# A change to a kernel

A Trainium2 kernel in raw Bass. Each change is traced through the code before it is run; then its result is given, and at the end why.

## The inputs

The reference program's inputs, by name, type and shape:

~~~text
x: float32 [6250, 256]
src: int32 [106250]
dst: int32 [106250]
L0_gnn_W1a: float32 [256, 256]
L0_gnn_b1a: float32 [256]
L0_gnn_W1b: float32 [256, 256]
L0_gnn_b1b: float32 [256]
L0_gnn_g1: float32 [256]
L0_gnn_be1: float32 [256]
L0_gnn_W2a: float32 [256, 256]
L0_gnn_b2a: float32 [256]
L0_gnn_W2b: float32 [256, 256]
L0_gnn_b2b: float32 [256]
L0_gnn_g2: float32 [256]
L0_gnn_be2: float32 [256]
L0_gnn_W3a: float32 [256, 256]
L0_gnn_b3a: float32 [256]
L0_gnn_W3b: float32 [256, 256]
L0_gnn_b3b: float32 [256]
L0_gnn_g3: float32 [256]
L0_gnn_be3: float32 [256]
L0_ffn_gate_w: float32 [256, 8]
L0_ffn_gate_b: float32 [8]
L0_ffn_w1: float32 [8, 256, 1024]
L0_ffn_b1: float32 [8, 1024]
L0_ffn_w2: float32 [8, 1024, 256]
L0_ffn_b2: float32 [8, 256]
~~~

## The kernel

This version passes the check below. Parts that the changes do not touch are left out, as marked.

~~~python
from contextlib import ExitStack
import numpy as np
import concourse.bass as bass
from concourse import mybir
F32 = mybir.dt.float32
F32R = mybir.dt.float32r
I32 = mybir.dt.int32
ALU = mybir.AluOpType
ACT = mybir.ActivationFunctionType
AX = mybir.AxisListType
P = 128
N = 6250
D = 256
HALVES = D // P
E_GNN = 106250
LAYERS = 3
EPS = 1e-5
TILES = -(-N // P)
NPAD = TILES * P
TAIL = N - (TILES - 1) * P
BATCH = 7
BATCHES = TILES // BATCH
SPLIT = BATCHES - 2
ROUTED = ((0, SPLIT * BATCH), (SPLIT * BATCH, TILES))
PAIRS = (BATCH + 1) // 2
CHUNKS = 4
GE = CHUNKS * P
GROUPS = -(-E_GNN // GE)
HALF_GROUPS = 4
SLOTS = HALF_GROUPS * CHUNKS
LOOPS = GROUPS // (2 * HALF_GROUPS)
HID_AT, OUT_AT, TURN_AT, KEEP_AT, ROWS_AT = 1, 3, 5, 4, 6
GROWS = GROUPS // 2
LAST_E = E_GNN - (GROUPS - 1) * GE
NODES_B = 2 * P
LAG = 3
FRONT = LAG * NODES_B
BLOCKS = LOOPS + 2
COLS = FRONT + NPAD + P
ARENA = TILES * (D + 2)
EXPERTS = 8
FF = 1024
FC = FF // P
CAP = -(-5 * N // (4 * EXPERTS))
CT = -(-CAP // P)
CAPP = CT * P
HALF_T = -(-CT // 2)
LAST_M = -(-(CAP - (CT - 1) * P) // 32) * 32
HALF_COLS = (HALF_T * P, (CT - HALF_T - 1) * P + LAST_M)
FINISH_AT = (1, 4, 8)
W_AT = 1
RPAIRS = CT // 2
ROW = D + 2
NO_SLOT = EXPERTS * CAPP
NEG_INF = float("-inf")
SLOW_STEPS = 2 + TILES * 6
assert TILES % BATCH == 0 and GROUPS % (2 * HALF_GROUPS) == 0
assert FRONT + N == (BLOCKS - 1) * NODES_B + TAIL
assert 0 < LAST_E < GE and GROWS <= P and CT % 2 == 0 and RPAIRS <= 4 and HALF_T * P <= 512
def gnn_moe_program(nc, t, out):
    with ExitStack() as ctx:
        def sb(name, shape, dt=F32):
            return ctx.enter_context(nc.sbuf_tensor(name, shape, dt))
        def sem(name):
            return ctx.enter_context(nc.semaphore(name))
        h_dram = [nc.dram_tensor(f"h_dram{i}", (FRONT + NPAD, D), F32, kind="Internal").ap() for i in range(LAYERS)]
        dispatch_dram = nc.dram_tensor("dispatch_dram", (EXPERTS * CAPP, ROW), F32, kind="Internal").ap()
        x_dram = nc.dram_tensor("x_dram", (NPAD, D), F32, kind="Internal").ap()
# ... lines 69 to 74 left out
        arena = sb("arena", [P, ARENA])
        tokens = arena[:, 0:TILES * ROW].rearrange("p (t d) -> p t d", d=ROW)
        at = 0
        def carve(words):
            nonlocal at
            at += words
            assert at <= ARENA
            return arena[:, at - words:at]
# ... lines 83 to 85 left out
        def carve_prep(dt=F32):
            return carve(2 * GE).bitcast(dt).rearrange("p (q e) -> p q e", q=2)
# ... lines 88 to 115 left out
        PARAMS = 1 + LAYERS * 6 + 2
        CONSTS = 14
        NVEC = VEC0 + LAYERS * 4 * HALVES
        vec_rows = arena[0:NVEC, ARENA - P:]
        assert prep0 + COLS <= ARENA - P and at <= ARENA - P
        vecs = sb("vecs", [P, NVEC])
# ... lines 122 to 132 left out
        ln_w = sb("ln_w", [P, 10, BATCH])
        TE = TILES * EXPERTS
        tok_i = sb("tok_i", [P, TILES], I32)
        exp_i = sb("exp_i", [P, TE], I32)
        route = sb("route", [P, 12, TILES])
        queued = sb("queued", [P, EXPERTS])
        scatter_idx = sb("scatter_idx", [P, TILES], I32)
        numbers = sb("numbers", [P, 2, CT], I32)
        weights = sb("weights", [P, 2, CT])
        W = HALVES * FF
        HM = 2 * FC * HALF_T * P
        agg_flat = agg[:, :, :].rearrange("p m n -> p (m n)")
        w_exp = agg_flat[:, 0:4 * W].rearrange("p (w o n) -> p w o n", w=2, o=2)
        at_bufT, at_y = 4 * W, 4 * W + 2 * HALVES * CAPP
        def as_parts(name, shape, at_byte):
            return nc.alloc_sbuf_tensor_at(name, shape, F32R, offset=at_byte)
        w_parts = as_parts("w_parts", [P, 2, 2, W], at_agg)
        bufT_parts = as_parts("bufT_parts", [P, 2, HALVES, CAPP], at_agg + 4 * at_bufT)
        hmid_parts = [as_parts(f"hmid_parts{n}", [P, 2, FC, HALF_T * P], at) for n, at in enumerate((at_x, at_arena))]
        y_out = agg_flat[:, at_y:at_y + CT * D].rearrange("p (c d) -> p c d", c=CT)
        hmid = [flat[:, 0:HM].rearrange("p (o f n) -> p o f n", o=2, f=FC) for flat in (x_flat, arena)]
# ... lines 154 to 159 left out
        def pair_tiles(p):
            return range(2 * p, min(2 * p + 2, BATCH))
        def tok_slot(p, n):
            q = p % 3
            assert FRONT >= 6 * P
            at = agg[:, q, 0:4 * P].rearrange("p (c w) -> p c w", w=D) if q < 2 else agg[:, :, 4 * P:6 * P]
            return at[:, 0:n, :]
        def pair_before(i, p):
            return PAIRS * i + (PAIRS if p == 0 else PAIRS + 1 if p == 3 else p + 1)
        nm_flat = nm[:, :, :].rearrange("p a b -> p (a b)")
        fm_flat = fm[:, :, :, :].rearrange("p a m b -> p (a m b)")
        def route_place(part, k):
            lo, hi = ROUTED[part]
            n = (hi - lo) * EXPERTS
            if part == 0:
                assert 7 * EXPERTS <= P
                return agg[:, 0, FRONT + k * n:FRONT + (k + 1) * n]
            return (nm_flat, fm_flat)[k // 4][:, k % 4 * n:(k % 4 + 1) * n]
        bank = [ctx.enter_context(nc.psum_tensor(f"bank{i}", [P, 512], F32)) for i in range(8)]
# ... lines 179 to 197 left out
        X_TILES = (range(0, 4), range(4, BATCH))
# ... lines 199 to 229 left out
        routed = sem("routed")
# ... lines 231 to 235 left out
        w_lo = [sem(f"w_lo{w}") for w in range(2)]
        b2_in = [sem(f"b2_in{i}") for i in range(2)]
        buf_in = [sem(f"buf_in{i}") for i in range(2)]
        bufT_turned = sem("bufT_turned")
        bufT_hi = sem("bufT_hi")
        bufT_copied = sem("bufT_copied")
        numbered = sem("numbered")
        f_summed = sem("f_summed")
        f_read = sem("f_read")
        f_split = sem("f_split")
        y_summed = sem("y_summed")
        y_added = sem("y_added")
        y_weighted = sem("y_weighted")
        fix = sem("fix")
        y_done = sem("y_done")
        y_cleared = sem("y_cleared")
        x_saved = sem("x_saved")
        xrow_in = [sem(f"xrow_in{c}") for c in range(CT)]
        out_prefilled = sem("out_prefilled")
        result_out = [sem(f"result_out{c}") for c in range(CT)]
        def gate(eng, semaphore, value):
            eng.wait_ge(semaphore, value)
            eng.sem_inc(gate_passed, 1)
        def queue_no(i, s):
            return (i, 1) if s == 0 else (i + 1, 0)
        def wgt(layer, which, k, m):
            return w_gnn[:, layer, which, k, m * P:(m + 1) * P]
        def vec(layer, which, m):
            c = VEC0 + (layer * 4 + which) * HALVES + m
            return vecs[:, c:c + 1]
        def places(is_short):
            if is_short:
                return short[0], short[1], nm[:, 2:3, :], bank[0:3]
            return hid, u_stage, nm[:, 0:2, :], bank[4:7]
        def x_into_agg(eng, copy, which, i):
            for j in X_TILES[which]:
                gate(eng, x_turned, i * BATCH + j + 1)
                copy(agg[:, :, bass.ds(FRONT + (i * BATCH + j) * P, P)],
                     bank[j][:, 0:D].rearrange("p (m n) -> p m n", m=HALVES)).then_inc(x_in_agg[which], 1)
        block = ctx.enter_context(nc.Block())
        @block.sync
        def _(sp):
            sp.wait_ge(cleared, 2)
            for flat, dst in ((t["dst"], dst_i), (t["src"], src_i)):
                sp.dma_start(dst[0:GROWS, 0, :],
                             flat[0:GROWS * GE].rearrange("(p e) -> p e", e=GE)).then_inc(edges_in, 16)
                sp.dma_start(dst[0:GROWS - 1, 1, :],
                             flat[GROWS * GE:(GROUPS - 1) * GE].rearrange("(p e) -> p e", e=GE)).then_inc(edges_in, 16)
                sp.dma_start(dst[GROWS - 1:GROWS, 1, 0:LAST_E],
                             flat[(GROUPS - 1) * GE:E_GNN].rearrange("(p e) -> p e", p=1)).then_inc(edges_in, 16)
            sp.wait_ge(cleared, 3)
            for i in range(BATCHES):
# ... lines 288 to 294 left out
            with sp.Fori(0, BATCHES) as i:
                for j in range(BATCH):
                    sp.wait_ge(x_normed, i * BATCH + j + 1)
                    sp.dma_start(h_dram[0][bass.ds(FRONT + (i * BATCH + j) * P, P), :], nm[:, j, :]).then_inc(stored[j], 16)
            def store_block(layer, i):
                sp.wait_ge(u_read, layer * BLOCKS + i + 2)
                sp.dma_start(h_dram[layer + 1][bass.ds(i * NODES_B, NODES_B), :].rearrange("(c p) d -> p c d", p=P),
                             places(False)[2]).then_inc(stored[0], 16)
            for layer in range(LAYERS - 1):
# ... lines 304 to 311 left out
                sp.dma_start(h_dram[layer + 1][(BLOCKS - 1) * NODES_B:(BLOCKS - 1) * NODES_B + P, :],
                             places(True)[2].rearrange("p c d -> p (c d)")).then_inc(stored[1], 16)
            def keep_batch(i, whole):
                gate(sp, h_read, i * PAIRS + 2 * PAIRS)
                here = bass.ds(i * BATCH * P, BATCH * P)
                batch = x_sb[:, bass.ds(i * BATCH, BATCH), :]
                sp.dma_start(x_dram[here, :].rearrange("(t p) d -> p t d", p=P), batch).then_inc(x_saved, 16)
                if whole:
                    sp.dma_start(out[here, :].rearrange("(t p) d -> p t d", p=P), batch).then_inc(out_prefilled, 16)
                for j in range(BATCH):
                    sp.wait_ge(tok_normed, i * BATCH + j + 1)
                    sp.dma_start(tokens[:, bass.ds(i * BATCH + j, 1), 0:D], nm[:, j:j + 1, :]).then_inc(tok_kept[j], 16)
# ... lines 324 to 330 left out
            def load_weights(w, e):
                src = t["L0_ffn_w1" if w == 0 else "L0_ffn_w2"]
                src = src[bass.ds(e, 1)] if not isinstance(e, int) else src[e:e + 1]
                c = HALVES if w == 0 else FC
                sp.dma_start(w_exp[:, w, 1, :].rearrange("p (c n) -> p c n", c=c),
                             src.rearrange("o (c p) n -> (o p) c n", p=P)).then_inc(w_in[w], 16)
            def load_b2(e, s):
                src = t["L0_ffn_b2"][bass.ds(e, 1), :] if not isinstance(e, int) else t["L0_ffn_b2"][e:e + 1, :]
                sp.dma_start(b2_rows[:, s], src.rearrange("o d -> (o d)").partition_broadcast(P)).then_inc(b2_in[s], 16)
            def load_buf(e, s):
                sp.dma_start(buf[:, s], dispatch_dram[bass.ds(e * CAPP, CAPP), :].rearrange(
                    "(c p) d -> p c d", p=P)).then_inc(buf_in[s], 16)
# ... lines 343 to 373 left out
        def _(pool):
# ... lines 375 to 429 left out
            for part, (lo, hi) in enumerate(ROUTED):
                pool.wait_ge(routed, part + 1)
                for j in range(BATCH):
                    pool.wait_ge(tok_kept[j], 16 * (hi // BATCH + 1))
# ... lines 434 to 441 left out
            def serve(i, s):
                e = 2 * i + s
                gate(pool, numbered, 2 * (e + 1))
                for c in range(CT):
                    if not (isinstance(e, int) and e == 0):
                        gate(pool, result_out[c], 16 * e)
                    pool.indirect_dma_start(
                        xrows[:, c, :], None, x_dram,
                        bass.IndirectOffsetOnAxis(ap=numbers[:, s, c:c + 1], axis=0)).then_inc(xrow_in[c], 16)
                for c in range(CT):
                    if c % 2 == 0:
                        gate(pool, y_done, e * RPAIRS + c // 2 + 1)
                    pool.indirect_dma_start(
                        out, bass.IndirectOffsetOnAxis(ap=numbers[:, s, c:c + 1], axis=0), xrows[:, c, :], None,
                        bounds_check=N - 1, oob_is_err=False).then_inc(result_out[c], 16)
            serve(0, 0)
            serve(0, 1)
            with pool.Fori(1, EXPERTS // 2) as i:
                for s in range(2):
                    serve(i, s)
        @block.scalar
        def _(act):
# ... lines 464 to 479 left out
            act.sem_inc(f_read, 4)
            def layer_norm_batch(i, nth, source, slot_free, done):
                act.wait_ge(ln_var, nth * BATCHES + i + 1)
                nc.scalar.activation(ln_w[:, 6, :], ln_w[:, 5, :], ACT.Sqrt).then_inc(ln_std, 1)
                gate(act, ln_ready, nth * BATCHES + i + 1)
                for j in range(BATCH):
                    slot_free(j)
                    nc.scalar.activation(nm[:, j:j + 1, :], source[:, bass.ds(i * BATCH + j, 1), :], ACT.Identity,
                                         bias=ln_w[:, 8, j:j + 1], scale=ln_w[:, 7, j:j + 1]).then_inc(done, 1)
            layer_norm_batch(0, 0, x_sb, lambda j: None, x_normed)
            with act.Fori(1, BATCHES) as i:
                def slot_free(j):
                    gate(act, stored[j], 16 * i)
                    gate(act, x_turned, (i - 1) * BATCH + j + 1)
# ... lines 494 to 501 left out
                def mlp_hid(b, size, is_short=False):
                    to, _, _, banks = places(is_short)
                    if not is_short:
                        gate(act, out_summed, b + 1)
                    gate(act, hid_summed, b + 1)
                    for m in range(HALVES):
                        ins = nc.scalar.activation(to[:, m, 0:size], banks[0][:, m * NODES_B:m * NODES_B + size], ACT.Relu,
                                                   bias=vec(layer, 0, m))
                    ins.then_inc(hid_ready, 1)
                def mlp_u(b, size, is_short=False):
                    _, to, _, banks = places(is_short)
                    if not is_short:
                        gate(act, u_kept, b + 1)
                        if layer < LAYERS - 1:
                            gate(act, u_turned, b + 1)
                    gate(act, out_summed, b + 2)
                    for m in range(HALVES):
                        ins = nc.scalar.activation(to[:, m, 0:size], banks[1][:, m * NODES_B:m * NODES_B + size], ACT.Relu,
                                                   bias=vec(layer, 1, m))
                    ins.then_inc(u_ready, 1)
# ... lines 522 to 558 left out
            for j in range(BATCH):
                act.wait_ge(stored[j], 16 * (BATCHES + (LAYERS - 1) * (BLOCKS - 1 if j == 0 else 1 if j == 1 else 0)))
            def h_norm(i):
                for m in range(HALVES):
                    ins = nc.scalar.activation(fm[:, :, m, :],
                                               agg[:, m, bass.ds(FRONT + i * BATCH * P, BATCH * P)].rearrange("p (j n) -> p j n", n=P),
                                               ACT.Identity, bias=bn_w[:, 4, m:m + 1], scale=bn_w[:, 3, m:m + 1])
                ins.then_inc(h_normed, 1)
            def tok_norm(i):
                def slot_free(j):
                    gate(act, tok_turned, i * PAIRS + j // 2 + 1)
                    gate(act, tok_kept[j], i * 16 + 16)
                layer_norm_batch(i, 1, x_sb, slot_free, tok_normed)
            def exponentials(part):
                act.wait_ge(exp_in, part + 1)
                nc.scalar.activation(route_place(part, 2), route_place(part, 1), ACT.Exp).then_inc(exp_done, 1)
# ... lines 575 to 581 left out
            exponentials(1)
            def hi_weights(w, e):
                gate(act, w_in[w], 16 * (e + 1))
                nc.scalar.copy(w_parts[:, w, 0, :], w_exp[:, w, 1, :]).then_inc(w_hi[w], 1)
            def weigh(s, e, c):
                gate(act, y_added, e * CT + c + 1 + 2)
                nc.scalar.activation(y_out[:, c, :], y_out[:, c, :], ACT.Copy, scale=weights[:, s, c:c + 1]).then_inc(y_weighted, 1)
            def expert(i, s, last=False):
                e = 2 * i + s
                for q in range(2 * FC):
                    n, f = q // FC, q % FC
                    if q % FC == 0:
                        gate(act, y_summed, e * CT) if not (isinstance(e, int) and e == 0) else None
                    gate(act, f_summed, e * 2 * FC + q + 1)
                    cols = HALF_COLS[n]
                    bias = vecs[:, bass.ds(e * FC + f, 1)] if not isinstance(e, int) else vecs[:, e * FC + f:e * FC + f + 1]
                    nc.scalar.activation(hmid_parts[n][:, 0, f, 0:cols], bank[q % 4][:, 0:cols], ACT.Relu, bias=bias)
                    nc.scalar.activation(hmid[n][:, 1, f, 0:cols], bank[q % 4][:, 0:cols], ACT.Relu, bias=bias).then_inc(f_read, 1)
                    if q == FC - 1:
                        hi_weights(1, e)
                for c in range(CT):
                    weigh(s, e, c)
                    if c == W_AT and not last:
                        hi_weights(0, e + 1)
            hi_weights(0, 0)
            act.wait_ge(y_cleared, 1)
            with act.Fori(0, EXPERTS // 2 - 1) as i:
                for s in range(2):
                    expert(i, s)
            expert(EXPERTS // 2 - 1, 0)
            expert(EXPERTS // 2 - 1, 1, True)
        @block.tensor
        def _(pe):
# ... lines 615 to 631 left out
            pe.wait_ge(tables_ready, 2)
            def turn_tile(src, j, done):
                for m in range(HALVES):
                    ins = pe.transpose(bank[j][:, m * P:(m + 1) * P], src(m), ident[:, :])
                ins.then_inc(done, 1)
            with pe.Fori(0, BATCHES) as i:
                for j in range(BATCH):
                    which = 0 if j in X_TILES[0] else 1
                    pe.wait_ge(x_in_agg[which], i * len(X_TILES[which]) + X_TILES[which].index(j) + 1)
                    pe.sem_inc(gate_passed, 1)
                    pe.wait_ge(x_normed, i * BATCH + j + 1)
# ... lines 643 to 649 left out
            for layer in range(LAYERS):
                width = D + 1 if layer == 0 else D
                def turn_partial(par, done):
                    if layer == 0:
                        pe.transpose(bank[2 + par][0:1, D:D + P], partial[:, par, D:D + 1], ident[:, :])
                    for m in range(HALVES):
                        ins = pe.transpose(bank[2 + par][:, m * P:(m + 1) * P], partial[:, par, m * P:(m + 1) * P], ident[:, :])
                    ins.then_inc(done, 1)
                def turn_sums(g, par):
                    pe.wait_ge(partial_copied, g + 1 + 2)
                    pe.sem_inc(gate_passed, 1)
                    gate(pe, added, g + 1)
                    turn_partial(par, sums_turned)
# ... lines 663 to 676 left out
                def mlp_second(idx, size, is_short=False):
                    b = layer * BLOCKS + idx
                    from_hid, _, _, banks = places(is_short)
                    gate(pe, hid_ready, b + 2)
                    if not is_short:
                        gate(pe, u_ready, b + 1)
                    for m in range(HALVES):
                        for k in range(HALVES):
                            ins = pe.matmul(banks[1][:, m * NODES_B:m * NODES_B + size], wgt(layer, 1, k, m), from_hid[:, k, 0:size],
                                            start=(k == 0), stop=(k == HALVES - 1))
                    ins.then_inc(out_summed, 1)
                def mlp_turn(idx, size, is_short=False):
                    b = layer * BLOCKS + idx
                    _, from_u, _, banks = places(is_short)
                    if layer < LAYERS - 1:
                        gate(pe, u_ready, b + 2)
                        if not is_short:
                            gate(pe, u_read, b + 1)
                        for c in range(size // P):
                            for m in range(HALVES):
                                ins = pe.transpose(banks[2][:, c * D + m * P:c * D + (m + 1) * P],
                                                   from_u[:, m, c * P:(c + 1) * P], ident[:, :])
                        ins.then_inc(u_turned, 1)
# ... lines 700 to 751 left out
            pe.wait_ge(wa_scaled, LAYERS - 1)
            def turn_pair(p, to, src, done):
                for n, j in enumerate(pair_tiles(p)):
                    for m in range(HALVES):
                        ins = pe.transpose(to[:, n * D + m * P:n * D + (m + 1) * P], src(j, m), ident[:, :])
                ins.then_inc(done, 1)
            def h_turn(i):
                pe.wait_ge(h_normed, i + 1)
                pe.sem_inc(gate_passed, 1)
                for p in range(PAIRS):
                    gate(pe, h_read, i * PAIRS + p + 1)
                    turn_pair(p, bank[p], lambda j, m: fm[:, j, m, :], h_turned)
            def score(i, meanwhile=None):
                def scores(p):
                    pe.wait_ge(tok_copied, i * PAIRS + p + 1 + PAIRS)
                    pe.sem_inc(gate_passed, 1)
                    tiles = pair_tiles(p)
                    for n, j in enumerate(tiles):
                        for m in range(HALVES):
                            ins = pe.matmul(bank[7][:, bass.ds((i * BATCH + j) * EXPERTS, EXPERTS)],
                                            tok_slot(p, len(tiles))[:, n, m * P:(m + 1) * P], gate_w[:, m, :],
                                            start=(m == 0), stop=(m == HALVES - 1))
                    ins.then_inc(tok_scored, 1)
                def turn_tokens(p):
                    gate(pe, tok_normed, i * BATCH + pair_tiles(p)[-1] + 1)
                    gate(pe, tok_copied, pair_before(i, p))
                    turn_pair(p, bank[4 + p % 3], lambda j, m: nm[:, j, m * P:(m + 1) * P], tok_turned)
# ... lines 779 to 786 left out
            def count(part):
                pe.wait_ge(chosen, part + 1)
                lo, hi = ROUTED[part]
                n = (hi - lo) * EXPERTS
                pe.matmul(bank[4][:, 0:n], upto[:, :], route_place(part, 4), start=True, stop=True).then_inc(counted, 1)
                pe.matmul(bank[5][:, 0:n], ones[:, :], route_place(part, 4), start=True, stop=True).then_inc(counted, 1)
                pe.wait_ge(routed, part + 1)
            h_turn(0)
            h_turn(1)
# ... lines 796 to 800 left out
            count(1)
            def turn_buf(i, s, c):
                gate(pe, bufT_copied, (2 * i + s) * CT + c + 1)
                for k in range(HALVES):
                    ins = pe.transpose(bank[6 + c % 2][:, k * P:(k + 1) * P], buf[:, s, c, k * P:(k + 1) * P], ident[:, :])
                ins.then_inc(bufT_turned, 1)
            def expert(i, s, last=False):
                e = 2 * i + s
                gate(pe, w_lo[0], e + 1)
                for q in range(2 * FC):
                    n, f = q // FC, q % FC
                    cols = HALF_COLS[n]
                    if f == 0:
                        gate(pe, bufT_copied, e * CT + (CT if n else HALF_T) + 2)
                    gate(pe, f_read, e * 2 * FC + q + 1)
                    for k in range(HALVES):
                        for a, b in ((0, 0), (0, 1), (1, 0)):
                            ins = pe.matmul(bank[q % 4][:, 0:cols],
                                            w_parts[:, 0, a, k * FF + f * P:k * FF + (f + 1) * P],
                                            bufT_parts[:, b, k, n * HALF_T * P:n * HALF_T * P + cols],
                                            start=(k == 0 and a + b == 0), stop=(k == HALVES - 1 and a == 1))
                    ins.then_inc(f_summed, 1)
                gate(pe, w_lo[1], e + 1)
                if not last:
                    ni, ns = queue_no(i, s)
                    gate(pe, buf_in[ns], 16 * (ni + 1))
                for c in range(CT):
                    if not last:
                        turn_buf(ni, ns, c)
                    n, at = c // HALF_T, c % HALF_T * P
                    if at == 0:
                        gate(pe, f_split, e * 2 * FC + (n + 1) * FC)
                    m = LAST_M if c == CT - 1 else P
                    gate(pe, y_added, e * CT + c + 1)
                    for f in range(FC):
                        for a, b in ((0, 0), (0, 1), (1, 0)):
                            ins = pe.matmul(bank[4 + c % 2][0:m, 0:D], hmid_parts[n][:, a, f, at:at + m],
                                            w_parts[:, 1, b, f * D:(f + 1) * D],
                                            start=(f == 0 and a + b == 0), stop=(f == FC - 1 and a == 1))
                    ins.then_inc(y_summed, 1)
            pe.wait_ge(buf_in[0], 16)
            for c in range(CT):
                turn_buf(0, 0, c)
            with pe.Fori(0, EXPERTS // 2 - 1) as i:
                for s in range(2):
                    expert(i, s)
            expert(EXPERTS // 2 - 1, 0)
            expert(EXPERTS // 2 - 1, 1, True)
        @block.vector
        def _(dve):
            steps = 0
            def link(ins):
                nonlocal steps
                steps += 1
                ins.then_inc(prep, 1)
                dve.wait_ge(prep, steps)
            dve.sem_inc(added, 2)
            dve.sem_inc(u_kept, 1)
# ... lines 859 to 864 left out
            G = slice(0, GROWS)
# ... lines 866 to 895 left out
            LN_STEPS = BATCH + 6
            def ln_stats(nb, j, tile):
                dve.bn_stats(ln_st[:, j, :], tile).then_inc(ln_steps, 1)
            def ln_finish(nb):
# ... lines 900 to 902 left out
                gate(dve, ln_steps, s0 + BATCH)
                dve.tensor_tensor(w(0), col(1), col(4), ALU.add).then_inc(ln_steps, 1)
                dve.tensor_tensor(w(1), col(1), col(4), ALU.subtract).then_inc(ln_steps, 1)
                dve.tensor_tensor(w(2), col(2), col(5), ALU.add).then_inc(ln_steps, 1)
# ... lines 907 to 915 left out
            def x_scales(i):
                for j in range(BATCH):
                    ln_stats(i, j, x_sb[:, bass.ds(i * BATCH + j, 1), :].rearrange("p a d -> p (a d)"))
                ln_finish(i)
# ... lines 920 to 934 left out
            for layer in range(LAYERS):
                def add_window(first, par, done):
                    if layer == 0:
                        counts = deg_row[0:1, bass.ds(first, P)]
                        dve.tensor_tensor(counts, counts, bank[2 + par][0:1, D:D + P], ALU.add)
                    window = agg[:, :, bass.ds(first, P)]
                    dve.tensor_tensor(window, window, bank[2 + par][:, 0:D].rearrange("p (m n) -> p m n", m=HALVES),
                                      ALU.add).then_inc(done, 1)
                def one_hots(g, gl, par):
                    dve.wait_ge(summed, g - 2 + 1 + 4)
                    dve.tensor_tensor(onehot[:, par], iota[:, :].unsqueeze(1).to_broadcast([P, CHUNKS, P]),
                                      rel_cols[:, bass.ds(gl * CHUNKS, CHUNKS)].unsqueeze(2).to_broadcast([P, CHUNKS, P]),
                                      ALU.is_equal).then_inc(onehot_ready, 1)
                def add_sums(g, gl, par):
                    first = dve.value_load(base_row[0:1, bass.ds(gl, 1)], min_val=0, max_val=N - 1)
                    gate(dve, added, g + 2)
                    gate(dve, sums_turned, g + 1 + 2)
                    add_window(FRONT + first, par, added)
                def mlp_keep(idx, size, real, is_short=False):
                    b = layer * BLOCKS + idx
                    u = places(is_short)[1]
                    gate(dve, u_ready, b + 2)
                    for m in range(HALVES):
                        dve.bn_stats(bn_st[:, m, bass.ds(idx, 1), :].rearrange("p a s -> p (a s)"), u[:, m, 0:real])
                    dve.tensor_copy(agg[:, :, bass.ds(idx * NODES_B, size)], u[:, :, 0:size]).then_inc(u_kept, 1)
                def mlp_rows(idx, size, is_short=False):
                    b = layer * BLOCKS + idx
                    _, _, to, banks = places(is_short)
                    if layer < LAYERS - 1:
                        if is_short:
                            gate(dve, stored[1], 16 * (BATCHES + layer))
                        else:
                            gate(dve, stored[0], 16 * (BATCHES + layer * (BLOCKS - 1) + idx))
                        gate(dve, u_turned, b + 2)
                        dve.tensor_copy(to.rearrange("p c d -> p (c d)"), banks[2][:, 0:size // P * D]).then_inc(u_read, 1)
# ... lines 970 to 1025 left out
                link(dve.tensor_tensor(bn_w[:, 5, :], bn_mv[:, :, 0], bn_w[:, 3, :], ALU.mult))
                dve.tensor_tensor(bn_w[:, 4, :], beta, bn_w[:, 5, :], ALU.subtract).then_inc(bn_ready, 1)
            def add_h(i):
                for p in range(PAIRS):
                    n = len(pair_tiles(p))
                    x_pair = x_sb[:, bass.ds(i * BATCH + 2 * p, n), :].rearrange("p a d -> p (a d)")
                    gate(dve, h_turned, i * PAIRS + p + 1)
                    dve.tensor_tensor(x_pair, x_pair, bank[p][:, 0:n * D], ALU.add).then_inc(h_read, 1)
                for j in range(BATCH):
                    gate(dve, h_read, i * PAIRS + j // 2 + 1 + PAIRS)
                    ln_stats(i + BATCHES, j, x_sb[:, bass.ds(i * BATCH + j, 1), :].rearrange("p a d -> p (a d)"))
                ln_finish(i + BATCHES)
            def copy_tokens(i):
                for p in range(PAIRS):
                    n = len(pair_tiles(p))
                    gate(dve, tok_turned, i * PAIRS + p + 1 + PAIRS)
                    gate(dve, tok_scored, pair_before(i, p))
                    dve.tensor_copy(tok_slot(p, n), bank[4 + p % 3][:, 0:n * D].rearrange("p (c w) -> p c w", w=D)).then_inc(tok_copied, 1)
            def by_tile(flat):
                return flat.rearrange("p (t e) -> p t e", e=EXPERTS)
            SHIFTED_MAX, SUM, INV, PROB, CHOICE_8, CHOICE, REAL, PLACE, KEPT, SENT, ROW_S, ROW_T = range(12)
            def route_part(part):
# ... lines 1048 to 1050 left out
                def row(r):
                    return route[:, r, lo:hi]
                def wide(r):
                    return row(r).unsqueeze(2).to_broadcast([P, hi - lo, EXPERTS])
# ... lines 1055 to 1060 left out
                link(dve.tensor_reduce(row(SHIFTED_MAX), by_tile(r_a), AX.X, ALU.max))
                dve.tensor_tensor(by_tile(r_b), by_tile(r_a), wide(SHIFTED_MAX), ALU.subtract).then_inc(exp_in, 1)
                dve.wait_ge(exp_done, part + 1)
                link(dve.tensor_reduce(row(SUM), by_tile(r_c), AX.X, ALU.add))
# ... lines 1065 to 1078 left out
                for e in range(EXPERTS):
                    dve.tensor_tensor_scan(r_a[:, e:n:EXPERTS], ones[:, 0:hi - lo], r_f[:, e:n:EXPERTS], 0.0, ALU.mult, ALU.add).then_inc(scanned, 1)
                dve.wait_ge(scanned, (part + 1) * EXPERTS)
                if part == 0:
                    link(dve.tensor_copy(queued[:, :], r_a[:, n - EXPERTS:n]))
                else:
                    link(dve.tensor_tensor(by_tile(r_a), by_tile(r_a), queued[:, :].unsqueeze(1).to_broadcast([P, hi - lo, EXPERTS]), ALU.add))
                link(dve.tensor_tensor(r_a, r_a, r_f, ALU.subtract))
                link(dve.tensor_tensor(r_a, r_a, bank[4][:, 0:n], ALU.add))
                link(dve.tensor_tensor(r_a, r_a, r_e, ALU.mult))
                link(dve.tensor_reduce(row(PLACE), by_tile(r_a), AX.X, ALU.add))
                link(dve.tensor_scalar(row(KEPT), row(PLACE), float(CAP), None, ALU.is_le))
                link(dve.tensor_tensor(row(SENT), row(KEPT), row(REAL), ALU.mult))
# ... lines 1092 to 1094 left out
                link(dve.tensor_copy(tokens[:, lo:hi, D:D + 1].bitcast(I32), tok_i[:, lo:hi].unsqueeze(2)))
                dve.tensor_copy(tokens[:, lo:hi, D + 1:D + 2], row(PROB).unsqueeze(2)).then_inc(routed, 1)
            add_h(0)
            with dve.Fori(1, SPLIT + 1) as i:
# ... lines 1099 to 1104 left out
            route_part(1)
            def lo_weights(w, e):
                gate(dve, w_hi[w], e + 1)
                dve.tensor_tensor(w_parts[:, w, 1, :], w_exp[:, w, 1, :], w_parts[:, w, 0, :].bitcast(F32), ALU.subtract).then_inc(w_lo[w], 1)
            def split_buf(i, s, c):
                t_no = (2 * i + s) * CT + c + 1
                turned_tile = bank[6 + c % 2][:, 0:D].rearrange("p (k n) -> p k n", k=HALVES)
                hi, lo = (bufT_parts[:, o, :, c * P:(c + 1) * P] for o in range(2))
                gate(dve, bufT_turned, t_no)
                dve.tensor_copy(hi, turned_tile).then_inc(bufT_hi, 1)
                gate(dve, bufT_hi, t_no)
                dve.tensor_tensor(lo, turned_tile, hi.bitcast(F32), ALU.subtract).then_inc(bufT_copied, 1)
            def finish_pair(i, s, r):
                e = 2 * i + s
                y2 = y_out[:, 2 * r:2 * r + 2, :].rearrange("p c d -> p (c d)")
                x2 = xrows[:, 2 * r:2 * r + 2, :].rearrange("p c d -> p (c d)")
                step = (e * RPAIRS + r) * 3
                gate(dve, y_weighted, e * CT + 2 * r + 2)
                if isinstance(e, int) and step == 0:
                    pass
                else:
                    gate(dve, y_done, e * RPAIRS + r)
                dve.tensor_scalar(finite, y2, 0.0, 0.0, ALU.mult, ALU.is_equal)
                dve.tensor_scalar(safe, y2, 1e4, -1e4, ALU.min, ALU.max).then_inc(fix, 1)
                gate(dve, fix, step + 1)
                dve.scalar_tensor_tensor(out=safe, in0=y2, scalar=NEG_INF, in1=safe, op0=ALU.is_ge, op1=ALU.mult).then_inc(fix, 1)
                gate(dve, fix, step + 2)
                dve.copy_predicated(safe, finite, y2).then_inc(fix, 1)
                gate(dve, fix, step + 3)
                for c in (2 * r, 2 * r + 1):
                    gate(dve, xrow_in[c], 16 * (e + 1))
                dve.tensor_tensor(x2, x2, safe, ALU.add).then_inc(y_done, 1)
            def expert(i, s, first=False, last=False):
                e = 2 * i + s
                pi, ps = (i, 0) if s == 1 else (i - 1, 1)
                ni, ns = queue_no(i, s)
                for q in range(2 * FC):
                    n, f = q // FC, q % FC
                    cols = HALF_COLS[n]
                    gate(dve, f_read, e * 2 * FC + q + 1 + 4)
                    whole = hmid[n][:, 1, f, 0:cols]
                    dve.tensor_tensor(hmid_parts[n][:, 1, f, 0:cols], whole, hmid_parts[n][:, 0, f, 0:cols].bitcast(F32), ALU.subtract).then_inc(f_split, 1)
                    if q == FC - 1:
                        lo_weights(1, e)
                    if not first and q in FINISH_AT[:RPAIRS - 1]:
                        finish_pair(pi, ps, FINISH_AT.index(q) + 1)
                gate(dve, b2_in[s], 16 * (i + 1))
                for c in range(CT):
                    if not last:
                        if c == 0:
                            take_numbers(ni, ns)
                        split_buf(ni, ns, c)
                    gate(dve, y_summed, e * CT + c + 1)
                    if not first and c % 2 == 0:
                        gate(dve, y_done, (e - 1) * RPAIRS + c // 2 + 1)
                    m = LAST_M if c == CT - 1 else P
                    dve.tensor_tensor(y_out[0:m, c, :], bank[4 + c % 2][0:m, 0:D], b2_rows[0:m, s], ALU.add).then_inc(y_added, 1)
                    if c == W_AT + 1 and not last:
                        lo_weights(0, e + 1)
                    if last and c % 2 == 1 and c > 1:
                        finish_pair(i, s, c // 2 - 1)
                if not last:
                    finish_pair(i, s, 0)
            def take_numbers(i, s):
                e = 2 * i + s
                gate(dve, buf_in[s], 16 * (i + 1))
                if not (isinstance(e, int) and e < 2):
                    for c in range(CT):
                        gate(dve, result_out[c], 16 * (e - 1))
                dve.tensor_copy(numbers[:, s, :], buf[:, s, :, D:D + 1].bitcast(I32).rearrange("p c o -> p (c o)")).then_inc(numbered, 1)
                dve.tensor_copy(weights[:, s, :], buf[:, s, :, D + 1:D + 2].rearrange("p c o -> p (c o)")).then_inc(numbered, 1)
            lo_weights(0, 0)
# ... lines 1177 to 1181 left out
            expert(0, 1)
            with dve.Fori(1, EXPERTS // 2 - 1) as i:
                for s in range(2):
                    expert(i, s)
            expert(EXPERTS // 2 - 1, 0)
            expert(EXPERTS // 2 - 1, 1, last=True)
            finish_pair(EXPERTS // 2 - 1, 1, RPAIRS - 1)
_INS = ["x", "src", "dst"] + [f"L0_gnn_{n}" for l in (1, 2, 3) for n in
                              (f"W{l}a", f"b{l}a", f"W{l}b", f"b{l}b", f"g{l}", f"be{l}")] + \
       [f"L0_ffn_{n}" for n in ("gate_w", "gate_b", "w1", "b1", "w2", "b2")]
def kernel(**inputs):
    import numpy as _np
    import concourse.bacc as _bacc
# ... lines 1195 to 1198 left out
    for name in _INS:
        a = _np.ascontiguousarray(inputs[name])
        arrays[f"in_{name}_dram"] = a
        args[name] = nc.dram_tensor(f"in_{name}_dram", a.shape, _mybir.dt.from_np(a.dtype), kind="ExternalInput").ap()
    out = nc.dram_tensor("out_dram", (N, D), _mybir.dt.float32, kind="ExternalOutput").ap()
# ... lines 1204 to 1207 left out
~~~

## The check

Each version is built for the chip and then run in the instruction-level simulator with its race detector on. The run must end, and the outputs must be finite and agree with the reference within bounds. A version can fail by a data race, a semaphore race, a deadlock, NaN or inf, wrong values, a read of memory that it has not written, or a refusal by the build. The simulator fills memory that was never written with NaN and refuses most reads of bytes that still belong to an earlier tile.

## Change 1, to the kernel above

~~~diff
--- before.py
+++ after.py
@@ -47,7 +47,7 @@
 HALF_T = -(-CT // 2)
 LAST_M = -(-(CAP - (CT - 1) * P) // 32) * 32
 HALF_COLS = (HALF_T * P, (CT - HALF_T - 1) * P + LAST_M)
-FINISH_AT = (1, 4, 8)
+FINISH_AT = (1, 4)
 W_AT = 1
 RPAIRS = CT // 2
 ROW = D + 2
@@ -56,7 +56,7 @@
 SLOW_STEPS = 2 + TILES * 6
 assert TILES % BATCH == 0 and GROUPS % (2 * HALF_GROUPS) == 0
 assert FRONT + N == (BLOCKS - 1) * NODES_B + TAIL
-assert 0 < LAST_E < GE and GROWS <= P and CT % 2 == 0 and RPAIRS <= 4 and HALF_T * P <= 512
+assert 0 < LAST_E < GE and GROWS <= P and CT % 4 == 0 and HALF_T * P <= 512
 def gnn_moe_program(nc, t, out):
     with ExitStack() as ctx:
         def sb(name, shape, dt=F32):
@@ -136,6 +136,8 @@
         exp_i = sb("exp_i", [P, TE], I32)
         route = sb("route", [P, 12, TILES])
         queued = sb("queued", [P, EXPERTS])
+        second_f = sb("second_f", [1, EXPERTS])
+        second = sb("second", [1, EXPERTS], I32)
         scatter_idx = sb("scatter_idx", [P, TILES], I32)
         numbers = sb("numbers", [P, 2, CT], I32)
         weights = sb("weights", [P, 2, CT])
@@ -256,6 +258,13 @@
         def gate(eng, semaphore, value):
             eng.wait_ge(semaphore, value)
             eng.sem_inc(gate_passed, 1)
+        def has_second(eng, e):
+            return eng.value_load(second[0:1, e:e + 1] if isinstance(e, int) else second[0:1, bass.ds(e, 1)],
+                                  min_val=0, max_val=1)
+        def skip(eng, semaphore, done, steps):
+            eng.wait_ge(semaphore, done)
+            eng.sem_inc(semaphore, steps)
+        H2 = CT - HALF_T
         def queue_no(i, s):
             return (i, 1) if s == 0 else (i + 1, 0)
         def wgt(layer, which, k, m):
@@ -451,6 +460,8 @@
                 for c in range(CT):
                     if c % 2 == 0:
                         gate(pool, y_done, e * RPAIRS + c // 2 + 1)
+                    if c >= HALF_T:
+                        gate(pool, xrow_in[c], 16 * (e + 1))
                     pool.indirect_dma_start(
                         out, bass.IndirectOffsetOnAxis(ap=numbers[:, s, c:c + 1], axis=0), xrows[:, c, :], None,
                         bounds_check=N - 1, oob_is_err=False).then_inc(result_out[c], 16)
@@ -588,21 +599,35 @@
                 nc.scalar.activation(y_out[:, c, :], y_out[:, c, :], ACT.Copy, scale=weights[:, s, c:c + 1]).then_inc(y_weighted, 1)
             def expert(i, s, last=False):
                 e = 2 * i + s
-                for q in range(2 * FC):
-                    n, f = q // FC, q % FC
-                    if q % FC == 0:
-                        gate(act, y_summed, e * CT) if not (isinstance(e, int) and e == 0) else None
-                    gate(act, f_summed, e * 2 * FC + q + 1)
+                def hidden(n):
+                    if not (isinstance(e, int) and e == 0):
+                        gate(act, y_summed, e * CT)
                     cols = HALF_COLS[n]
-                    bias = vecs[:, bass.ds(e * FC + f, 1)] if not isinstance(e, int) else vecs[:, e * FC + f:e * FC + f + 1]
-                    nc.scalar.activation(hmid_parts[n][:, 0, f, 0:cols], bank[q % 4][:, 0:cols], ACT.Relu, bias=bias)
-                    nc.scalar.activation(hmid[n][:, 1, f, 0:cols], bank[q % 4][:, 0:cols], ACT.Relu, bias=bias).then_inc(f_read, 1)
-                    if q == FC - 1:
-                        hi_weights(1, e)
-                for c in range(CT):
+                    for f in range(FC):
+                        q = n * FC + f
+                        gate(act, f_summed, e * 2 * FC + q + 1)
+                        bias = vecs[:, bass.ds(e * FC + f, 1)] if not isinstance(e, int) else vecs[:, e * FC + f:e * FC + f + 1]
+                        nc.scalar.activation(hmid_parts[n][:, 0, f, 0:cols], bank[q % 4][:, 0:cols], ACT.Relu, bias=bias)
+                        nc.scalar.activation(hmid[n][:, 1, f, 0:cols], bank[q % 4][:, 0:cols], ACT.Relu, bias=bias).then_inc(f_read, 1)
+                more = has_second(act, e)
+                hidden(0)
+                hi_weights(1, e)
+                with act.If(more > 0):
+                    hidden(1)
+                with act.Else():
+                    skip(act, f_read, e * 2 * FC + FC + 4, FC)
+                act.end_ifs()
+                for c in range(HALF_T):
                     weigh(s, e, c)
                     if c == W_AT and not last:
                         hi_weights(0, e + 1)
+                with act.If(more > 0):
+                    for c in range(HALF_T, CT):
+                        weigh(s, e, c)
+                with act.Else():
+                    skip(act, y_weighted, e * CT + HALF_T, H2)
+                act.end_ifs()
+            act.wait_ge(routed, 2)
             hi_weights(0, 0)
             act.wait_ge(y_cleared, 1)
             with act.Fori(0, EXPERTS // 2 - 1) as i:
@@ -806,27 +831,20 @@
                 ins.then_inc(bufT_turned, 1)
             def expert(i, s, last=False):
                 e = 2 * i + s
-                gate(pe, w_lo[0], e + 1)
-                for q in range(2 * FC):
-                    n, f = q // FC, q % FC
+                def first_layer(n):
                     cols = HALF_COLS[n]
-                    if f == 0:
-                        gate(pe, bufT_copied, e * CT + (CT if n else HALF_T) + 2)
-                    gate(pe, f_read, e * 2 * FC + q + 1)
-                    for k in range(HALVES):
-                        for a, b in ((0, 0), (0, 1), (1, 0)):
-                            ins = pe.matmul(bank[q % 4][:, 0:cols],
-                                            w_parts[:, 0, a, k * FF + f * P:k * FF + (f + 1) * P],
-                                            bufT_parts[:, b, k, n * HALF_T * P:n * HALF_T * P + cols],
-                                            start=(k == 0 and a + b == 0), stop=(k == HALVES - 1 and a == 1))
-                    ins.then_inc(f_summed, 1)
-                gate(pe, w_lo[1], e + 1)
-                if not last:
-                    ni, ns = queue_no(i, s)
-                    gate(pe, buf_in[ns], 16 * (ni + 1))
-                for c in range(CT):
-                    if not last:
-                        turn_buf(ni, ns, c)
+                    gate(pe, bufT_copied, e * CT + (CT if n else HALF_T) + 2)
+                    for f in range(FC):
+                        q = n * FC + f
+                        gate(pe, f_read, e * 2 * FC + q + 1)
+                        for k in range(HALVES):
+                            for a, b in ((0, 0), (0, 1), (1, 0)):
+                                ins = pe.matmul(bank[q % 4][:, 0:cols],
+                                                w_parts[:, 0, a, k * FF + f * P:k * FF + (f + 1) * P],
+                                                bufT_parts[:, b, k, n * HALF_T * P:n * HALF_T * P + cols],
+                                                start=(k == 0 and a + b == 0), stop=(k == HALVES - 1 and a == 1))
+                        ins.then_inc(f_summed, 1)
+                def second_layer(c):
                     n, at = c // HALF_T, c % HALF_T * P
                     if at == 0:
                         gate(pe, f_split, e * 2 * FC + (n + 1) * FC)
@@ -838,6 +856,34 @@
                                             w_parts[:, 1, b, f * D:(f + 1) * D],
                                             start=(f == 0 and a + b == 0), stop=(f == FC - 1 and a == 1))
                     ins.then_inc(y_summed, 1)
+                gate(pe, w_lo[0], e + 1)
+                more = has_second(pe, e)
+                first_layer(0)
+                with pe.If(more > 0):
+                    first_layer(1)
+                with pe.Else():
+                    gate(pe, bufT_copied, (e + 1) * CT + 2)
+                    skip(pe, f_summed, e * 2 * FC + FC, FC)
+                pe.end_ifs()
+                gate(pe, w_lo[1], e + 1)
+                if not last:
+                    ni, ns = queue_no(i, s)
+                    gate(pe, buf_in[ns], 16 * (ni + 1))
+                for c in range(HALF_T):
+                    if not last:
+                        turn_buf(ni, ns, c)
+                    second_layer(c)
+                with pe.If(more > 0):
+                    for c in range(HALF_T, CT):
+                        if not last:
+                            turn_buf(ni, ns, c)
+                        second_layer(c)
+                with pe.Else():
+                    if not last:
+                        for c in range(HALF_T, CT):
+                            turn_buf(ni, ns, c)
+                    skip(pe, y_summed, e * CT + HALF_T, H2)
+                pe.end_ifs()
             pe.wait_ge(buf_in[0], 16)
             for c in range(CT):
                 turn_buf(0, 0, c)
@@ -1082,6 +1128,9 @@
                 if part == 0:
                     link(dve.tensor_copy(queued[:, :], r_a[:, n - EXPERTS:n]))
                 else:
+                    link(dve.tensor_tensor(second_f[:, :], r_a[0:1, n - EXPERTS:n], queued[0:1, :], ALU.add))
+                    link(dve.tensor_scalar(second_f[:, :], second_f[:, :], float(HALF_T * P), None, ALU.is_gt))
+                    link(dve.tensor_copy(second[:, :], second_f[:, :]))
                     link(dve.tensor_tensor(by_tile(r_a), by_tile(r_a), queued[:, :].unsqueeze(1).to_broadcast([P, hi - lo, EXPERTS]), ALU.add))
                 link(dve.tensor_tensor(r_a, r_a, r_f, ALU.subtract))
                 link(dve.tensor_tensor(r_a, r_a, bank[4][:, 0:n], ALU.add))
@@ -1134,36 +1183,73 @@
                 for c in (2 * r, 2 * r + 1):
                     gate(dve, xrow_in[c], 16 * (e + 1))
                 dve.tensor_tensor(x2, x2, safe, ALU.add).then_inc(y_done, 1)
+            def finish_second(i, s, more):
+                e = 2 * i + s
+                with dve.If(more > 0):
+                    for r in range(HALF_T // 2, RPAIRS):
+                        finish_pair(i, s, r)
+                with dve.Else():
+                    skip(dve, fix, 3 * (e * RPAIRS + HALF_T // 2), 3 * (H2 // 2))
+                    skip(dve, y_done, e * RPAIRS + HALF_T // 2, H2 // 2)
+                dve.end_ifs()
             def expert(i, s, first=False, last=False):
                 e = 2 * i + s
                 pi, ps = (i, 0) if s == 1 else (i - 1, 1)
                 ni, ns = queue_no(i, s)
-                for q in range(2 * FC):
-                    n, f = q // FC, q % FC
+                def split_hidden(n, f):
                     cols = HALF_COLS[n]
-                    gate(dve, f_read, e * 2 * FC + q + 1 + 4)
-                    whole = hmid[n][:, 1, f, 0:cols]
-                    dve.tensor_tensor(hmid_parts[n][:, 1, f, 0:cols], whole, hmid_parts[n][:, 0, f, 0:cols].bitcast(F32), ALU.subtract).then_inc(f_split, 1)
-                    if q == FC - 1:
-                        lo_weights(1, e)
-                    if not first and q in FINISH_AT[:RPAIRS - 1]:
-                        finish_pair(pi, ps, FINISH_AT.index(q) + 1)
-                gate(dve, b2_in[s], 16 * (i + 1))
-                for c in range(CT):
-                    if not last:
-                        if c == 0:
-                            take_numbers(ni, ns)
-                        split_buf(ni, ns, c)
+                    gate(dve, f_read, e * 2 * FC + n * FC + f + 1 + 4)
+                    dve.tensor_tensor(hmid_parts[n][:, 1, f, 0:cols], hmid[n][:, 1, f, 0:cols],
+                                      hmid_parts[n][:, 0, f, 0:cols].bitcast(F32), ALU.subtract).then_inc(f_split, 1)
+                def add_bias(c):
                     gate(dve, y_summed, e * CT + c + 1)
                     if not first and c % 2 == 0:
                         gate(dve, y_done, (e - 1) * RPAIRS + c // 2 + 1)
                     m = LAST_M if c == CT - 1 else P
                     dve.tensor_tensor(y_out[0:m, c, :], bank[4 + c % 2][0:m, 0:D], b2_rows[0:m, s], ALU.add).then_inc(y_added, 1)
+                if not first:
+                    more_before = has_second(dve, 2 * pi + ps)
+                for f in range(FC):
+                    split_hidden(0, f)
+                    if f == FINISH_AT[0] and not first:
+                        for r in range(1, HALF_T // 2):
+                            finish_pair(pi, ps, r)
+                    if f == FINISH_AT[1] and not first:
+                        finish_second(pi, ps, more_before)
+                lo_weights(1, e)
+                more = has_second(dve, e)
+                with dve.If(more > 0):
+                    for f in range(FC):
+                        split_hidden(1, f)
+                with dve.Else():
+                    skip(dve, f_split, e * 2 * FC + FC, FC)
+                dve.end_ifs()
+                gate(dve, b2_in[s], 16 * (i + 1))
+                if not last:
+                    take_numbers(ni, ns)
+                for c in range(HALF_T):
+                    if not last:
+                        split_buf(ni, ns, c)
+                    add_bias(c)
                     if c == W_AT + 1 and not last:
                         lo_weights(0, e + 1)
-                    if last and c % 2 == 1 and c > 1:
-                        finish_pair(i, s, c // 2 - 1)
-                if not last:
+                if last:
+                    for r in range(HALF_T // 2):
+                        finish_pair(i, s, r)
+                with dve.If(more > 0):
+                    for c in range(HALF_T, CT):
+                        if not last:
+                            split_buf(ni, ns, c)
+                        add_bias(c)
+                with dve.Else():
+                    if not last:
+                        for c in range(HALF_T, CT):
+                            split_buf(ni, ns, c)
+                    skip(dve, y_added, e * CT + HALF_T + 2, H2)
+                dve.end_ifs()
+                if last:
+                    finish_second(i, s, more)
+                else:
                     finish_pair(i, s, 0)
             def take_numbers(i, s):
                 e = 2 * i + s
@@ -1185,7 +1271,6 @@
                     expert(i, s)
             expert(EXPERTS // 2 - 1, 0)
             expert(EXPERTS // 2 - 1, 1, last=True)
-            finish_pair(EXPERTS // 2 - 1, 1, RPAIRS - 1)
 _INS = ["x", "src", "dst"] + [f"L0_gnn_{n}" for l in (1, 2, 3) for n in
                               (f"W{l}a", f"b{l}a", f"W{l}b", f"b{l}b", f"g{l}", f"be{l}")] + \
        [f"L0_ffn_{n}" for n in ("gate_w", "gate_b", "w1", "b1", "w2", "b2")]
~~~

### Trace

1. Hunks in order.
   - `FINISH_AT` becomes `(1, 4)`, and the assert asks for `CT % 4 == 0`.
   - `second_f` and `second` are new SBUF rows `[1, 8]`, 32 bytes each.
   - `has_second`, `skip` and `H2` are new helpers.
   - Pool gains a wait on `xrow_in[c]` for `c >= HALF_T`.
   - ScalarE splits its hidden and weigh loops under `If`/`Else`, skipping `f_read` and `y_weighted`, and gains `act.wait_ge(routed, 2)`.
   - TensorE splits both layers likewise, skipping `f_summed` and `y_summed` (banks 0-3, 4-5, 6-7).
   - `route_part(1)` writes `second`.
   - VectorE gains `finish_second`, splits `expert`, and skips `fix`, `y_done`, `f_split` and `y_added`. The trailing `finish_pair` goes.

2. Constants: TILES = 49, CAP = ceil(31250/32) = 977, CT = 8, HALF_T = 4, H2 = 4, RPAIRS = 4, FC = 8, LAST_M = 96, HALF_COLS = (512, 480). 8 % 4 = 0, and 4 * 128 = 512 fits one bank, so both asserts hold.

3. Who writes `second`? In part 1, after `dve.wait_ge(scanned, ...)`, three linked instructions produce it: the inclusive scan's last tile plus `queued`, then `is_gt` 512.0, then a copy to I32. Each `link` waits for its own completion, which covers the VectorE read-after-write hazard in the Trainium skill's page on VectorE. The operands are partition 0, legal and in one quadrant. The sum reads `r_a` before the existing add of `queued` to `r_a`, so `queued` is not counted twice. `route_part` is partly left out, so how `r_f` is filled is not printed.

4. Do other engines read `second` too early? `routed` reaches 2 only after those links. ScalarE has the new `act.wait_ge(routed, 2)`. TensorE waits in `count(1)` with `pe.wait_ge(routed, part + 1)`. VectorE waited on its own `prep`. Pool does not read it. All readers are ordered, and nothing printed rewrites `second`.

5. First layer when `more` is 0, e = 0.
   - TensorE raises `f_summed` to 8; its skip waits for 8 and adds 8, giving 16.
   - ScalarE's `f_read` starts at 4, reaches 12, then skips to 20.
   - VectorE's `f_split` reaches 8, then 16.
   - Expert 1: TensorE q = 0 needs `f_read` 17, and 20 is there, given only after all eight reads of banks 0-3. q = 4 needs 21, the first read of expert 1. ScalarE needs `f_summed` 17 for its first read.
   - For e = 7 the starts are 112, 116 and 112 and the arithmetic repeats. No skip can satisfy a wait intended for unfinished work, because each skip first waits for the full count of the same engine's own increments.

6. Second layer, e = 0, skipped. `y_summed` 4 to 8; `y_added` (starting at 2, as `e * CT + c + 1 + 2` implies) 6 to 10; `y_weighted` 4 to 8. Expert 1's tile 0 on bank 4 needs `y_added` 9. The 10 comes after VectorE's bias add of tiles 2 and 3, so banks 4 and 5 are drained. `weigh` for c = 3 needs `y_added` 6, which is met before the skip. Mixed branches across experts agree, since both leave the same totals.

7. Could ScalarE overwrite `hmid` of the previous expert? `hidden(n)` gates on `y_summed >= e * CT`. When the half ran, TensorE had waited on `f_split` for it before its matmuls. When skipped, nobody touched that half. `hi_weights(1, e)` still follows that gate, so `w_parts[1]` is free. `hi_weights(0, e + 1)` follows `weigh` of c = 1, which depends on TensorE's second layer, issued after both first halves; matmuls complete in program order per the Trainium skill's TensorE page.

8. Are the buffer transposes kept in both branches? TensorE issues `turn_buf` for c = 0..3 unconditionally and for c = 4..7 in both branches; VectorE matches with `split_buf`. Each gates through `bufT_copied`/`bufT_turned`, so banks 6 and 7 alternate correctly. Splits for e + 1 overwrite `bufT_parts` only after transposes queued behind e's matmuls. TensorE's `Else` also keeps `gate(pe, bufT_copied, (e + 1) * CT + 2)`, replacing the wait lost with the half.

9. Finishing. `finish_pair` r = 0 runs at the end of e, r = 1 at f = 1 of e + 1, then r = 2, 3 or the skip at f = 4. For e = 0 skipped, `fix` waits 6 and adds 6 to 12; `y_done` waits 2 and adds 2 to 4. Expert 1's r = 0 has step 12 and asks for `fix` 13 and `y_done` 4: consistent. In the last expert r = 0, 1 run after `add_bias(3)`, then `finish_second` covers 2 and 3, replacing the removed last line. `weigh` through c = 3 needs only `y_added` 8e + 6, already given, so this does not stall.

10. Does the skip let Pool scatter `xrows` before the gather lands? Formerly VectorE's `xrow_in` wait inside `finish_pair` ordered it. The skipped pairs lose that wait, but Pool's new `gate(pool, xrow_in[c], 16 * (e + 1))` restores it exactly for c = 4..7. For c = 0..3 `finish_pair` always runs. The next gather waits on `result_out[c]`, so the semaphore's increments remain one at a time.

11. Are the unadded rows wrong in `out`? With a count at most 512, slots 512 onward hold no token. The scatter carries `bounds_check=N - 1, oob_is_err=False`, and padding inside used tiles relies on the same numbers. The fill of `dispatch_dram` is left out.

12. `take_numbers(ni, ns)` overwrites slot contents of expert e - 1. It waits `result_out[c]` at 16e, needing all scatters of e - 1; their `y_done` was complete at f = 4, earlier on VectorE, so there is no cycle. `weights` of e - 1: `finish_pair` r = 1 waited `y_weighted` through tile 3, and in the taken branch through tile 7. `y_out` reuse is gated by `y_done` and holds after skips.

13. `gate_passed` now counts differently per branch. No printed line waits on it. Loads of sync's `load_buf`, `load_weights` and `load_b2` are gated in lines left out; the totals they could wait on are preserved.

14. Weighing: no fault appears in the printed lines. The riskiest access is Pool's scatter of `xrows[:, c, :]` after a skipped finish, closed by the added `xrow_in` gate; next is the conditional counting, closed by each skip's own wait. Residual risk lies in `value_load` and branches on TensorE and ScalarE, on which the Trainium skill does not say anything. The forecast is a pass.

Verdict before the run: it passes the check (chance of passing: 83 in 100).

### Result

The version passed the check.

## Why change 1 passed

A near version failed with a data race:

~~~text
RaceCondition: Single-core race (core 0)
READ(arena) without proper synchronization with prior op WRITE(arena) that updates xrow_in4 to 64, but this READ only waited on xrow_in4 >= 48. Both are SDMA packets (numbered per (queue, engine) ring, over the whole run, in the order their producers registered them): prior is packets on SWDGE queue 0 (qPoolDynamic) engines 0,1,2,3,4,5,6,7,8,9,10,11,12,13,14,15 (#2597 on engine 0); current is packets on SWDGE queue 0 (qPoolDynamic) engines 0,1,2,3,4,5,6,7,8,9,10,11,12,13,14,15 (#2605 on engine 0): same ring (engine 0), but no packet from #2597 up to (not including) #2605 carries DMB, and a bit [cut]
[cut]
~~~

From that version to this one:

~~~diff
--- before.py
+++ after.py
@@ -461,4 +461,6 @@
                     if c % 2 == 0:
                         gate(pool, y_done, e * RPAIRS + c // 2 + 1)
+                    if c >= HALF_T:
+                        gate(pool, xrow_in[c], 16 * (e + 1))
                     pool.indirect_dma_start(
                         out, bass.IndirectOffsetOnAxis(ap=numbers[:, s, c:c + 1], axis=0), xrows[:, c, :], None,
~~~

The easiest place to break was the order between Pool's gather into `xrows[:, c, :]` and its scatter out of it. That order used to run through VectorE: `finish_pair` waits on `xrow_in[c]`, then raises `y_done`, on which Pool gates. When an expert has at most 512 rows, `finish_second` skips pairs 2 and 3 and raises `y_done` with no such wait, so for tiles 4 to 7 the chain is gone. The new `gate(pool, xrow_in[c], 16 * (e + 1))` under `if c >= HALF_T` puts it back.

The near version lacks only those two lines. Its message names the `arena` write that brings `xrow_in4` to 64, which is 16 * (3 + 1), the gather of tile 4 for expert 3; the read waited only for 48, expert 2's count. The reader is likely expert 3's scatter on its skipped branch, with 48 likely learned from expert 2's finished pair.

The message puts both on the same ring and still finds no order. The Trainium skill's DMA page agrees: two DMAs through one engine and queue are not ordered, and the completion semaphore is what orders them. The near version on a chip: not run.

The trace in hindsight. The forecast was right. Step 10 decided it: it saw that the skipped pairs lose the `xrow_in` wait and named the Pool gate that restores it, the very line whose absence fails. Recounted, the skip sums of steps 5, 6 and 9 hold: 20 for `f_read`, 10 for `y_added`, 12 for `fix` and 4 for `y_done`. Step 5's "No skip can satisfy a wait intended for unfinished work" is too broad: the `y_done` skip waits for VectorE's own increments and still lets Pool's `y_done` gate pass while the gather is in flight, which is the fault of the near version.

Step 14 is false in "does not say anything": the skill's advanced details page times a compare-and-branch at about 108 ns, though it gives no rule for such branches. Step 6's start of `y_added`, step 11's fill of `dispatch_dram` and step 13's sync gates rested on left-out lines. The pass settles these doubts for the simulator; a chip was not run.

To carry over. When a branch skips a step but still raises its completion semaphore, list every wait inside the skipped step and check that each consumer of that semaphore regains the waits it relied on, DMA completions above all. A DMA that reads what an earlier DMA on the same queue wrote is not ordered behind it by the queue; a wait on the earlier one's semaphore first orders them.
